# A change to a kernel

A Trainium2 kernel in Tile for eight cores. Each change is traced through the code before it is run; then its result is given, and at the end why.

## The inputs

From the reference program:

~~~python
kernel_name = 'mk_metaformer_d1_conv_nhwc256_r2_0e5ce5'
~~~

The reference program's inputs, by name, type and shape, before any split over the cores:

~~~text
x: bfloat16 [1, 192, 192, 128]
L0_conv_l_pair: bfloat16 [1, 192, 192, 128]
L0_conv_protein_pair: bfloat16 [1, 192, 192, 128]
L0_conv_inter_pair: bfloat16 [1, 192, 192, 128]
L0_conv_z_mask: bfloat16 [1, 192, 192]
L0_conv_ln_g: bfloat16 [128]
L0_conv_ln_b: bfloat16 [128]
L0_conv_lnc_g: bfloat16 [64]
L0_conv_lnc_b: bfloat16 [64]
L0_conv_Wg1: bfloat16 [128, 64]
L0_conv_bg1: bfloat16 [64]
L0_conv_Wg2: bfloat16 [128, 64]
L0_conv_bg2: bfloat16 [64]
L0_conv_Wg3: bfloat16 [128, 64]
L0_conv_bg3: bfloat16 [64]
L0_conv_W1: bfloat16 [128, 64]
L0_conv_b1: bfloat16 [64]
L0_conv_W2: bfloat16 [128, 64]
L0_conv_b2: bfloat16 [64]
L0_conv_W3: bfloat16 [128, 64]
L0_conv_b3: bfloat16 [64]
L0_conv_Wend: bfloat16 [128, 128]
L0_conv_bend: bfloat16 [128]
L0_conv_Wsum: bfloat16 [64, 128]
L0_conv_bsum: bfloat16 [128]
L0_ffn_Wr: bfloat16 [128, 8]
L0_ffn_br: bfloat16 [8]
L0_ffn_W1: bfloat16 [8, 128, 256]
L0_ffn_b1: bfloat16 [8, 256]
L0_ffn_W2: bfloat16 [8, 256, 128]
L0_ffn_b2: bfloat16 [8, 128]
L0_ffn_gamma: bfloat16 [128]
L0_ffn_beta: bfloat16 [128]
~~~

## The kernel

This version passes the check below. Parts that the changes do not touch are left out, as marked.

~~~python
import concourse.bass as bass
import concourse.tile as tile
from concourse import mybir
from concourse.libnrt import PhysicalAddress, logical_to_physical_core_id
from concourse.kernels.custom_comms.operand import get_peer_info
from concourse.masks import make_identity
A = mybir.ActivationFunctionType
ALU = mybir.AluOpType
AX = mybir.AxisListType
BF = mybir.dt.bfloat16
F32 = mybir.dt.float32
I32 = mybir.dt.int32
RG = [list(range(8))]
MAGIC = float(0x5F3759DF)
NTOK = 192 * 192
CAP = 5760.0
def input_shard_spec():
    s = ("core_a", "core_b", "hbm")
    return {
        "x": (None, s, None, None),
        "L0_conv_inter_pair": (None, s, None, None),
        "L0_conv_z_mask": (None, s, None),
        "L0_conv_l_pair": (None, None, s, None),
        "L0_conv_protein_pair": (None, None, s, None),
    }
def kernel(tc, ins, outs):
    nc = tc.nc
    V, S, P, T, SP = nc.vector, nc.scalar, nc.gpsimd, nc.tensor, nc.sync
    out = outs[0]
    pieces = [[(0, 0, 2)], [(0, 2, 6)], [(1, 0, 4)], [(1, 4, 6), (2, 0, 2)], [(2, 2, 6)], [(3, 0, 4)],
              [(3, 4, 6), (4, 0, 2)], [(4, 2, 6)], [(5, 0, 4)], [(5, 4, 6)]]
# ... lines 32 to 34 left out
    ):
        mm_cm = tc.psum_pool(name="mm", bufs=3)
        mmp = mm_cm.__enter__()
        wk = tc.sbuf_pool(name="work", bufs=2)
        wk_cm, wk = wk, wk.__enter__()
        sm_cm = tc.psum_pool(name="small", bufs=1)
        smp = sm_cm.__enter__()
        bank = smp.tile([128, 512], F32, name="bank")
        bank_bc = bank[:, 0:384].bitcast(BF)
        bank_st = bank[:, 384:456].rearrange("p (a s) -> p a s", s=2)
        def mm(n=128, name="mm"):
            return mmp.tile([128, 2, 512], F32, name=name, tag="mm")
        ones = cst.tile([128, 128], BF, name="ones")
# ... lines 48 to 51 left out
        ident = cst.tile([128, 128], BF, name="ident")
# ... lines 53 to 57 left out
        def load_row(v, u, nm):
            t = big.tile([128, 2, 6, 128], BF, name=nm, offset=[32768, 96832, 99904][u])
            SP.dma_start(
                out=t[:], in_=v[1536 * u:1536 * u + 1536, :].rearrange("(h p a) c -> p h a c", h=2, p=128)
            )
            return t
        def load_col(v, u, nm, perm):
            t = wk.tile([96, 2, 8, 128], BF, name=nm, tag="nat", bufs=4)
            if perm:
                for hi in range(2):
                    SP.dma_start(out=t[:, hi], in_=v[:, 8 * u:8 * u + 8, :].rearrange(
                        "(a h b) k c -> h a b k c", h=2, b=4)[hi])
                return t
            SP.dma_start(out=t[:], in_=v[:, 8 * u:8 * u + 8, :].rearrange("(i p) k c -> p i k c", p=96))
            return t
        ET = mybir.EngineType
        x_nat = []
        for u in range(3):
            t = wk.tile([128, 2, 6, 128], BF, name=f"x_nat{u}", tag="nat", bufs=4)
# ... lines 77 to 81 left out
        wraw = big.tile([128, 512], BF, name="wraw", offset=53760)
        w_order = ["Wg1", "W1", "Wg2", "W2", "Wg3", "W3", "Wend"]
        def load_w(n, eng):
            w = ins["L0_conv_" + n]
            pos = 64 * w_order.index(n)
            eng.dma_start(out=wraw[:, pos:pos + w.shape[1]], in_=w[:, :])
        for n in w_order[4:]:
            load_w(n, S)
        bt = cst.tile([8, 128], BF, name="bt")
        gt = cst.tile([4, 128], BF, name="gt")
# ... lines 92 to 102 left out
        inv = cst.tile([128, 1], BF, name="inv")
        V.memset(inv[:], 1.0 / 128)
        ind2 = cst.tile([128, 2], BF, name="ind2")
# ... lines 106 to 108 left out
        warm = cst.tile([128, 8], F32, name="warm")
        S.activation(warm[:, 0:1], inv[:], A.Sigmoid)
        cmat = cst.tile([128, 128], BF, name="cmat")
        V.tensor_scalar(cmat[:], ident[:], 1.0 / 128, None, ALU.subtract)
        cmat64 = cst.tile([64, 64], BF, name="cmat64")
        V.tensor_scalar(cmat64[:], ident[0:64, 0:64], 1.0 / 64, None, ALU.subtract)
        def tr_tile(name, big_slot=False):
            if big_slot:
                return mm(name=name)[:, 0, :].bitcast(BF)
            return smp.tile([128, 1024], BF, name=name, tag="tr", bufs=1)[:]
        lncol = cst.tile([128, 4], F32, name="lncol")
        lnb = cst.tile([128, 2], BF, name="lnb")
        wscl = big.tile([128, 512], BF, name="wscl", offset=54784)
        wc = cst.tile([128, 512], BF, name="wc")
        colb = cst.tile([128, 8], F32, name="colb")
        wss = cst.tile([64, 128], BF, name="wss")
        wsc = cst.tile([128, 128], BF, name="wsc")
        wsraw = cst.tile([64, 128], BF, name="wsraw")
        m_hc = big.tile([128, 3, 768], BF, name="m_hc", offset=49152)
        def load_masks():
            SP.dma_start(out=wsraw[:], in_=ins["L0_conv_Wsum"][:, :])
            for h in range(2):
                SP.dma_start(
                    out=m_hc[64 * h:64 * h + 64],
                    in_=ins["L0_conv_z_mask"][:, :, :].rearrange(
                        "b (u h k) s -> h b u (k s)", u=3, h=2)[h].to_broadcast([64, 3, 768]))
        def prep_a():
            pc = mm(name="pc")[:, 0, :]
            T.matmul(pc[:, 0:4], gt[:], ident[0:4, 0:4], start=True, stop=True)
            V.tensor_copy(lncol[:, 0:2], pc[:, 0:2])
            V.tensor_copy(lncol[0:64, 2:4], pc[0:64, 2:4])
            V.tensor_copy(lnb[:, 0:1], pc[:, 1:2])
            V.tensor_copy(lnb[0:64, 1:2], pc[0:64, 3:4])
            V.tensor_scalar(wscl[:], wraw[:], lncol[:, 0:1], 0.375, ALU.mult, ALU.mult)
            V.tensor_scalar(wss[:], wsraw[:], lncol[0:64, 2:3], None, ALU.mult)
        def prep_b():
            pw = mm(name="pw")
            T.matmul(pw[:, 0, :], cmat[:], wscl[:], start=True, stop=True)
            for h in range(2):
                T.matmul(pw[64 * h:64 * h + 64, 1, 0:128], cmat64[:], wss[:], start=True, stop=True)
            V.tensor_copy(wc[:], pw[:, 0, :])
            V.tensor_copy(wsc[:], pw[:, 1, 0:128])
        def prep_c():
            pm = mm(name="pb")
            pb = pm[:, 0, :]
            T.matmul(pb[:, 0:8], bt[:], ident[0:8, 0:8], start=True, stop=False)
            for j in range(6):
                for h in range(2):
                    T.matmul(pb[64 * h:64 * h + 64, j:j + 1], wraw[:, 64 * j:64 * j + 64], lnb[:, 0:1],
                             start=False, stop=False)
            T.matmul(pb[:, 6:7], wraw[:, 384:512], lnb[:, 0:1], start=False, stop=False)
            T.matmul(pb[:, 7:8], wsraw[:], lnb[0:64, 1:2], start=False, stop=True)
            V.tensor_copy(colb[:], pb[:, 0:8])
        def newton_steps(m, e2, n, dst, eps, gain=1.0):
            m2 = wk.tile([128, 64], F32, name="nwm2", tag="nwm2", bufs=2)[:, :n]
            v = wk.tile([128, 64], F32, name="nwv", tag="nwv", bufs=3)[:, :n]
            y = wk.tile([128, 64], F32, name="nwy", tag="nwy", bufs=2)[:, :n]
            t = wk.tile([128, 64], F32, name="nwt", tag="nwt", bufs=2)[:, :n]
            w = wk.tile([128, 64], F32, name="nww", tag="nww", bufs=2)[:, :n]
            return [
                lambda: S.activation(m2, m, A.Square),
                lambda: V.scalar_tensor_tensor(v, e2, eps, m2, ALU.add, ALU.subtract),
            ] + rsqrt_steps(v, y, t, w, dst, gain)
        def rsqrt_steps(v, y, t, w, dst, gain=1.0):
            steps = [
                lambda: V.tensor_scalar(y.bitcast(I32), v.bitcast(I32), -0.5, MAGIC, ALU.mult, ALU.add),
                lambda: V.scalar_tensor_tensor(t, y, 1.0, y, ALU.mult, ALU.mult),
                lambda: V.tensor_tensor(t, t, v, ALU.mult),
                lambda: V.scalar_tensor_tensor(w, t, -10.0 / 3, t, ALU.add, ALU.mult),
            ]
            if gain == 1.0:
                return steps + [lambda: V.scalar_tensor_tensor(dst, w, 5.0, y, ALU.add, ALU.mult)]
            return steps + [lambda: V.tensor_scalar(w, w, 5.0, gain, ALU.add, ALU.mult),
                            lambda: V.tensor_tensor(dst, w, y, ALU.mult)]
        def rstd_act(m, e2, n, dst, eps):
            m2 = wk.tile([128, 64], F32, name="nwm2", tag="nwm2", bufs=2)[:, :n]
            v = wk.tile([128, 64], F32, name="nwv", tag="nwv", bufs=3)[:, :n]
            S.activation(m2, m, A.Square)
            V.scalar_tensor_tensor(v, e2, eps, m2, ALU.add, ALU.subtract)
            S.activation(m2, v, A.Sqrt)
            with nc.allow_low_precision(reason="the factor is used in bf16"):
                V.reciprocal(dst, m2)
        GX = (1.0 + 1e-5) ** -0.5
        EX = 1e-11 / (1.0 + 1e-5)
        def bcast(rs, h, name, spare=False):
            bc = tr_tile(name)[:, 0:768] if spare else bank_bc
            for a in range(6):
                T.transpose(bc[:, 128 * a:128 * a + 128], rs[:, h, a:a + 1].to_broadcast([128, 128]), ident[:])
            return bc
        queue = []
        values = []
        def main_op():
            if queue:
                queue.pop(0)()
        def gate(xs, gi, vi, dst, at=False):
            G = mm(name="G")
# ... lines 205 to 209 left out
            sg = wk.tile([128, 2, 384], BF, name="sg", tag="sg", bufs=3)
            S.activation(sg[:], G[:, :, 0:384], A.Sigmoid, bias=colb[:, gi:gi + 1])
            def value():
                W = mm(name="Vv")
# ... lines 214 to 227 left out
        d_ab1 = big.tile([96, 2, 8, 192], BF, name="d_ab1", offset=0)
        d_ab2 = big.tile([96, 2, 8, 192], BF, name="d_ab2", offset=6144)
        d_pp = big.tile([96, 2, 8, 192], BF, name="d_pp", offset=12288)
        d_lp = big.tile([96, 2, 8, 192], BF, name="d_lp", offset=18432)
        recv = big.tile([128, 12, 192], BF, name="recv", offset=73728)
        ssum = big.tile([9, 8], F32, name="ssum", offset=96768)
        shared = [d_ab1, d_ab2, d_pp, d_lp, recv, ssum]
        with tc.collective(replica_groups=RG, shared_outs=[t[:] for t in shared], sems=7) as cc:
            sems = cc.sems
            xraw = big.tile([128, 6, 768], BF, name="xraw", offset=78336)
            xs_x = big.tile([128, 24 * 192], BF, name="xs_x", offset=58368)
            s_ab1 = wk.tile([128, 3, 768], BF, name="s_ab1", tag="s_gate", bufs=2)
            s_ab2 = big.tile([128, 3, 768], BF, name="s_ab2", offset=24576)
            abip = big.tile([128, 3, 768], BF, name="abip", offset=67584)
            gm = big.tile([128, 6, 768], BF, name="gm", offset=87552)
            s_g = {"ab1": s_ab1}
            nats, raws, rss, xss, sts, items, later = {}, {}, {}, {}, {}, [], []
            def load(t, u):
                if t == 0:
                    return x_nat[u]
                return load_col((lpv, ppv)[t - 1], u, f"nat{t}_{u}", t == 2)
            def stage_a(i):
# ... lines 250 to 259 left out
                if t == 3:
                    if h == 0:
                        xss[t, u] = wk.tile([128, 1536], BF, name="xs_i", tag="nat", bufs=4)[:]
# ... lines 263 to 265 left out
                else:
                    raw = xraw[:, 2 * u + h] if t == 0 else wk.tile([128, 768], BF, name="rawc", tag="rawc", bufs=13)[:]
# ... lines 268 to 276 left out
            def warm_tr(tr, n):
                for k in range(n):
                    T.transpose(tr[:, 768 + 128 * (k % 2):896 + 128 * (k % 2)], ident[:], ident[:])
            nops, pops, lazy = [], [], []
            def natural_ops():
                s6 = wk.tile([128, 36, 6], F32, name="ns6", tag="ns6", bufs=1)
                d, w, v, y, t, rs = [wk.tile([128, 36], F32, name=m, tag=m, bufs=1) for m in
                                     ("nsd", "nsw", "nsv", "nsy", "nst", "nsr")]
                def col(c):
                    return nats[3, c // 12][:, c // 6 % 2, c % 6]
# ... lines 287 to 298 left out
            def natural(i):
                for ops, n in ((nops, slot_n.get(i, 0)), (pops, int(i in (16, 17, 18)))):
                    for f in ops[:n]:
                        f()
                    del ops[:n]
            sqs = {}
            def stage_sq(i):
                sqs[i] = wk.tile([128, 768], BF, name="sq", tag="sq", bufs=4)
                if i in (10, 12, 15, 17):
                    S.activation(sqs[i][:], raws[i], A.Square)
                elif i in (7, 9, 11, 13):
                    P.tensor_tensor(sqs[i][:], raws[i], raws[i], ALU.mult)
                else:
                    V.tensor_tensor(sqs[i][:], raws[i], raws[i], ALU.mult)
                for _ in range(4 if i < LAG else 1):
                    main_op()
            def stage_st(i):
# ... lines 316 to 322 left out
                if i % 6 == 5:
                    rss[t] = wk.tile([128, 6, 6], BF, name="rs", tag="rs", bufs=2)
# ... lines 325 to 330 left out
            def stage_b(i, late):
                t, u, h = i // 6, i % 6 // 2, i % 2
                while i % 6 == 0 and queue:
                    main_op()
                if h == 0:
                    xss[t, u] = (xs_x[:, 1536 * u:1536 * u + 1536] if t == 0 else
                                 wk.tile([128, 1536], BF, name="xs", tag="xs_c", bufs=2)[:])
                bc = bcast(rss[t], 2 * u + h, "bc", late and h == 1)
                V.tensor_tensor(xss[t, u][:, 768 * h:768 * h + 768], raws[i], bc, ALU.mult)
                main_op()
                if h == 1:
                    items.extend(stage_c(t, u))
            def send_units(dst, src, u, sem):
                n = 0
                for h in range(2):
                    n += cc.remote_dma_broadcast_einops(
                        dst[32 * u:32 * u + 32, h],
                        src[64 * h:64 * h + 64, u].rearrange("c (k n) -> c k n", k=4),
                        remote_sem=sem, rearrange="R (S c) k n -> S (R k) c n")
                return n
            tot = {1: 0, 2: 0, 0: 0}
            def g_ab1(u):
                ab1 = wk.tile([128, 768], BF, name="ab1", tag="ab1", bufs=2)
                gate(xss[0, u], 0, 1, ab1[:])
                def mask():
                    P.tensor_tensor(s_ab1[:, u], ab1[:], m_hc[:, u], ALU.mult)
                    tot[0] += send_units(d_ab1, s_ab1, u, sems[0])
                    if u == 2:
                        cc.wait_inc(sems[0], tot[0], acquire=[d_ab1[:]])
                later.append(mask)
            def g_ab2(u):
                ab2 = wk.tile([128, 768], BF, name="ab2", tag="ab1", bufs=2)
                gate(xss[0, u], 2, 3, ab2[:])
                def mask():
                    P.tensor_tensor(s_ab2[:, u], ab2[:], m_hc[:, u], ALU.mult)
                    if u == 2:
                        n = 0
                        for h in range(2):
                            n += cc.remote_dma_broadcast_einops(
                                d_ab2[:, h], s_ab2[64 * h:64 * h + 64].rearrange("c u (k n) -> c (u k) n", k=4),
                                remote_sem=sems[1], rearrange="R (S c) k n -> S (R k) c n")
                        cc.wait_inc(sems[1], n, acquire=[d_ab2[:]])
                later.append(mask)
            def g_col(t, u):
                if u == 0:
                    s_g[t] = wk.tile([128, 3, 768], BF, name=f"s_c{t}", tag="s_gate", bufs=2)
                dst, sem = (d_lp, sems[3]) if t == 1 else (d_pp, sems[2])
                gate(xss[t, u], 0 if t == 1 else 2, 1 if t == 1 else 3, s_g[t][:, u])
                def send():
                    if t == 2:
                        tot[t] += send_units(dst, s_g[t], u, sem)
                    elif u == 2:
                        for h in range(2):
                            tot[t] += cc.remote_dma_broadcast_einops(
                                dst[:, h], s_g[t][64 * h:64 * h + 64].rearrange("c u (k n) -> c (u k) n", k=4),
                                remote_sem=sem, rearrange="R (S c) k n -> S (R k) c n")
                    if u == 2:
                        cc.wait_inc(sem, tot[t], acquire=[dst[:]])
                later.append(send)
            def g_ab3(u):
                ab3 = wk.tile([128, 768], BF, name="ab3", tag="ab1", bufs=2)
                gate(xss[0, u], 4, 5, ab3[:])
                later.append(lambda: P.tensor_tensor(abip[:, u], ab3[:], m_hc[:, u], ALU.mult))
            def g_ip(u):
                gip = wk.tile([128, 768], BF, name="gip", tag="gip", bufs=2)
                gate(xss[3, u], 0, 1, gip[:], True)
                later.append(lambda: P.tensor_tensor(abip[:, u], abip[:, u], gip[:], ALU.mult))
            def g_e(b):
                E = mm(name="E")
                for j in range(2):
                    c0 = 768 * b + 384 * j
                    T.matmul(E[:, j, 0:384], wc[:, 384:512], xs_x[:, c0:c0 + 384], start=True, stop=True)
                S.activation(gm[:, b].rearrange("p (j n) -> p j n", j=2), E[:, :, 0:384], A.Sigmoid,
                             bias=colb[:, 6:7])
                lazy.append(lambda: P.tensor_tensor(gm[:, b], gm[:, b], maskB[:, 768 * b:768 * b + 768], ALU.mult))
            def stage_c(t, u):
                if t == 0:
                    return [lambda: g_ab1(u), lambda: g_ab2(u)]
                if t == 3:
                    return [lambda: g_ip(u)]
                return [lambda: g_col(t, u)]
            neg = cst.tile([128, 9], BF, name="neg")
            pws = []
            def ffn_prep_a():
                V.memset(wr_raw[:, 8:9], 1.0 / 128)
                V.memset(neg[:], 0.0)
                V.memset(neg[:, 8:9], -1.0)
                P.iota(tie[:], pattern=[[1, 8]], base=0, channel_multiplier=0, allow_small_or_imprecise_dtypes=True)
                P.iota(iot[:], pattern=[[0, 1]], base=0, channel_multiplier=1, allow_small_or_imprecise_dtypes=True)
            def ffn_prep_b():
                pw1 = tr_tile("pw1").bitcast(F32)
                T.matmul(pw1[:, 0:16], b1raw[:], ident[0:16, 0:16], start=True, stop=True)
                T.matmul(pw1[0:9, 16:24], neg[:], wr_raw[:, 0:8], start=True, stop=False)
                T.matmul(pw1[0:9, 16:24], ident[0:8, 0:9], ident[0:8, 0:8], start=False, stop=True)
                T.matmul(pw1[:, 128:256], ones[0:1, :], rows2[:, 0:128], start=True, stop=True)
                T.matmul(pw1[:, 264:265], rows2[:, 128:256], ones[0:1, 0:1], start=True, stop=True)
                T.matmul(pw1[:, 256:264], ones[0:1, :], rows2[:, 256:264], start=True, stop=True)
                pws.append(pw1)
            def ffn_prep_c():
# ... lines 430 to 436 left out
                b2m = cst.tile([8, 1], F32, name="b2m")
# ... lines 438 to 441 left out
            def w1_prep(*qs):
                for q in qs:
                    pq = tr_tile("pq", q > 1).bitcast(F32)
                    T.matmul(pq, cmat[:], w1raw[:].rearrange("p e f -> p (e f)")[:, 512 * q:512 * q + 512],
                             start=True, stop=True)
                    (V.tensor_copy if q > 1 else S.copy)(w1c[:, 512 * q:512 * q + 512], pq)
            w1raw = w2raw = None
            def ffn_loads_a():
                SP.dma_start(out=maskB[:], in_=ins["L0_conv_z_mask"][:, :, :].rearrange("b r s -> b (r s)").to_broadcast([128, 4608]))
                SP.dma_start(out=b1raw[:], in_=ins["L0_ffn_b1"][:, :].rearrange("e (h f) -> (e h) f", h=2))
                SP.dma_start(out=b2raw[:], in_=ins["L0_ffn_b2"][:, :])
                SP.dma_start(out=wr_raw[:, 0:8], in_=ins["L0_ffn_Wr"][:, :])
                SP.dma_start(out=rows2[:, 0:128], in_=ins["L0_ffn_gamma"][:].unsqueeze(0))
                SP.dma_start(out=rows2[:, 128:256], in_=ins["L0_ffn_beta"][:].unsqueeze(0))
                SP.dma_start(out=rows2[:, 256:264], in_=ins["L0_ffn_br"][:].unsqueeze(0))
            def ffn_loads():
                nonlocal w1raw, w2raw
                w1raw = big.tile([128, 8, 256], BF, name="w1raw", offset=24576)
                SP.dma_start(out=w1raw[:], in_=ins["L0_ffn_W1"][:, :, :].rearrange("e d f -> d e f"))
                w2raw = big.tile([128, 8, 2, 128], BF, name="w2raw", offset=28672)
                SP.dma_start(out=w2raw[:], in_=ins["L0_ffn_W2"][:, :, :].rearrange("e (h f) d -> f e h d", h=2))
            b1raw = cst.tile([16, 128], BF, name="b1raw")
            b2raw = cst.tile([8, 128], BF, name="b2raw")
            wr_raw = cst.tile([128, 9], BF, name="wr_raw")
            rows2 = cst.tile([1, 264], BF, name="rows2")
            maskB = cst.tile([128, 24 * 192], BF, name="maskB")
            w1c = big.tile([128, 8 * 256], BF, name="w1c", offset=105472)
            w2c = big.tile([128, 16, 128], BF, name="w2c", offset=109568)
            tie = cst.tile([128, 8], F32, name="tie")
            iot = cst.tile([8, 1], F32, name="iot")
            b2c = cst.tile([8, 4, 128], BF, name="b2c")
            b1c = cst.tile([128, 16], F32, name="b1c")
            rmat = cst.tile([9, 8], F32, name="rmat")
            gammaB = cst.tile([128, 128], F32, name="gammaB")
            brB = cst.tile([128, 8], F32, name="brB")
            betac = cst.tile([128, 1], F32, name="betac")
            e_ab2 = big.tile([96, 2, 16, 96], BF, name="e_ab2", offset=36864)
            blk = big.tile([96, 2, 8, 192], BF, name="blk", offset=43008)
            w2mean = cst.tile([128, 16], F32, name="w2mean")
            def w2_mean(q):
                V.tensor_reduce(w2mean[:, 4 * q:4 * q + 4], w2raw[:].rearrange("p e h d -> p (e h) d")[:, 4 * q:4 * q + 4],
                                AX.X, ALU.add)
            def einsum(k):
                hi, cg = k // 2, k % 2
                B = mm(name="B")
                for cq in range(4):
                    c = 4 * cg + cq
                    o = B[0:96, cq // 2, (cq % 2) * 192:(cq % 2) * 192 + 192]
                    for hk in range(2):
                        T.matmul(o, e_ab2[:, hk, 2 * c + hi], d_lp[:, hk, c], start=hk == 0, stop=False)
                    for hk in range(2):
                        T.matmul(o, d_pp[:, hk, c, 96 * hi:96 * hi + 96], d_ab1[:, hk, c],
                                 start=False, stop=hk == 1)
                dst = blk[:, hi, 4 * cg:4 * cg + 4].rearrange("p (j c) n -> p j (c n)", j=2)
                S.copy(dst[:, 0], B[0:96, 0, 0:384])
                V.tensor_copy(dst[:, 1], B[0:96, 1, 0:384])
                if cg == 0:
                    return
                n = cc.remote_dma_broadcast_einops(recv[64 * hi:64 * hi + 64], blk[:, hi], remote_sem=sems[4 + hi],
                                                   rearrange="R (S i) c j -> S (R c) i j")
                if hi == 1:
                    for h in range(2):
                        cc.wait_inc(sems[4 + h], n, acquire=[recv[64 * h:64 * h + 64]])
            def ab2_in(q):
                sh, g = q // 2, q % 2
                tr = tr_tile("tre", True)
                for k in range(8):
                    c, hi = 4 * g + k // 2, k % 2
                    T.transpose(tr[0:96, 96 * k:96 * k + 96],
                                d_ab2[:, hi, c].rearrange("p (m s) -> p s m", s=2)[:, sh], ident[0:96, 0:96])
                dst = e_ab2[:, sh, 8 * g:8 * g + 8].rearrange("p f n -> p (f n)")
                S.copy(dst, tr[0:96, 0:768])
# ... lines 514 to 516 left out
            LAG = 11
# ... lines 518 to 520 left out
            for j in range(18):
                slot_st.setdefault(j + (3 if j < 9 else 2), []).append(j)
            slot_n = {3: 1, 4: 1, 5: 2, 6: 2, 7: 1, 8: 1, 9: 5, 10: 8, 11: 5, 12: 5, 13: 5, 14: 11, 15: 4, 16: 4, 17: 4, 18: 4, 19: 2}
            prep = {3: load_masks, 6: prep_a, 7: prep_b, 10: prep_c, 16: ffn_loads_a, 18: ffn_loads, 20: ffn_prep_a,
                    27: ffn_prep_b, 28: ffn_prep_c}
            order_cm = tc.manual_schedule(engines={ET.PE, ET.Activation, ET.DVE, ET.Pool, ET.SP})
            order_cm.__enter__()
            if True:
# ... lines 529 to 531 left out
                for n in w_order[:4]:
                    load_w(n, SP)
                i = 0
                natural_ops()
                while i < 33 or items or idle or later or queue or values or extra or lazy:
                    now, later = later, []
                    ready, items[:] = items[:], []
                    if i % 2 == 0 and 8 <= i + 6 < 18:
                        nats[(i + 6) // 6, (i + 6) % 6 // 2] = load((i + 6) // 6, (i + 6) % 6 // 2)
                    if i in (0, 2, 4):
# ... lines 542 to 549 left out
                    for f in now:
                        f()
                    if i >= 21 and lazy:
                        lazy.pop(0)()
                    natural(i)
# ... lines 555 to 559 left out
                    if ready:
                        ready.pop(0)()
                    elif idle and (0, 2) in xss and i > LAG + 6:
                        idle.pop(0)()
                    for j in slot_st.get(i, ()):
                        stage_st(j)
                    if 10 <= i < 18:
                        warm_tr(tr, {10: 22, 11: 8, 12: 8, 13: 8, 14: 8, 15: 6, 16: 4, 17: 3}[i])
                    if i >= 17 and extra:
                        extra.pop(0)()
                    if 29 <= i < 33:
# ... lines 571 to 586 left out
                P.tensor_tensor(w2c[:], w2raw[:].rearrange("p e h d -> p (e h) d"),
                                w2mean[:].unsqueeze(2).to_broadcast([128, 16, 128]), ALU.subtract)
            wk_cm.__exit__(None, None, None)
            wk_cm = tc.sbuf_pool(name="work2", bufs=2, reuse_waits="tile")
            wk = wk_cm.__enter__()
            x1, xs1, x1b = [None] * 6, [None] * 6, [None] * 6
            tb = smp.tile([128, 1024], BF, name="tb", tag="tr", bufs=1)
            lgt = tb[:].bitcast(F32)[0:9, 0:384]
            spare = tb[:].bitcast(F32)[:, 384:512]
            lsum = cst.tile([9, 1], F32, name="lsum")
            def busy_pe(n, src=None):
                for k in range(n):
                    T.matmul(spare, ones[:], (ident if src is None else src)[:, 0:128], start=True, stop=True)
            tl = {}
            def t_bs(u):
                Bs = wk.tile([128, 768], BF, name="Bs", tag="Bs", bufs=3)
                V.tensor_tensor(Bs[:], recv[:, 4 * u:4 * u + 4].rearrange("p i j -> p (i j)"), abip[:, u], ALU.add)
                tl["Bs", u] = Bs
            def t_bq(u):
                Bs = tl["Bs", u]
                Bq = wk.tile([128, 768], BF, name="Bq", tag="sq", bufs=3)
                if u != 1:
                    V.tensor_tensor(Bq[:], Bs[:], Bs[:], ALU.mult)
                else:
                    S.activation(Bq[:], Bs[:], A.Square)
                tl["Bq", u] = Bq
            def t_st(u):
                Bs, Bq = tl["Bs", u], tl["Bq", u]
                st = bank[:, 384 + 24 * u:408 + 24 * u].rearrange("p (s a h) -> p s a h", s=2, h=2)
                for a in range(6):
                    T.matmul(st[:, 0, a, :], Bs[:, 128 * a:128 * a + 128], ind2[:], start=True, stop=True)
                    T.matmul(st[:, 1, a, :], Bq[:, 128 * a:128 * a + 128], ind2[:], start=True, stop=True)
            def t_r1(u0, u1, between=()):
                n = u1 - u0
                st = bank[:, 384 + 24 * u0:384 + 24 * u1].rearrange("p (u s a) -> p u s a", u=n, s=2)
                rbm, m2, v = [wk.tile([128, n, 12], t, name=f"{m}{u0}", bufs=1)
                              for m, t in (("rbm", BF), ("rm2", F32), ("rv", F32))]
                S.activation(m2[:], st[:, :, 0], A.Square)
                V.scalar_tensor_tensor(v[:], st[:, :, 1], 1e-5, m2[:], ALU.add, ALU.subtract)
                for g, *b in between:
                    g(*b)
# ... lines 628 to 632 left out
            def t_bn(*units):
                bcs = mm(name="bcB")
                for k, u in enumerate(units):
                    rbm, bc = tl["rbm", u], bcs[:, k, :].bitcast(BF)[:, 0:768]
                    for a in range(6):
                        for h in range(2):
                            T.transpose(bc[64 * h:64 * h + 64, 128 * a:128 * a + 128],
                                        rbm[:, a, h:h + 1].to_broadcast([128, 64]), ident[:])
                for k, u in enumerate(units):
                    tl["bc", u] = bcs[:, k, :].bitcast(BF)[:, 0:768]
            def t_bnv(u):
                Bn = wk.tile([128, 768], BF, name="Bn", tag="Bn", bufs=3)
                V.tensor_tensor(Bn[:], tl["Bs", u][:], tl["bc", u], ALU.mult)
                tl["Bn", u] = Bn
            def t_p2(u, h):
                hs = slice(64 * h, 64 * h + 64)
                P2 = mm(name="P2")
                for j in range(2):
                    T.matmul(P2[:, j, 0:384], wsc[hs], tl["Bn", u][hs, 384 * j:384 * j + 384], start=True, stop=True)
                t1 = wk.tile([128, 768], BF, name="t1", tag="t1", bufs=3)
                S.activation(t1[:].rearrange("p (j n) -> p j n", j=2), P2[:, :, 0:384], A.Identity,
                             bias=colb[:, 7:8])
                tl["t", u, h] = t1
            def t_x1(u, h):
                b = 2 * u + h
                tmp = wk.tile([128, 768], BF, name="tmp", tag="tmp", bufs=2)
                V.tensor_tensor(tmp[:], tl["t", u, h][:], gm[:, b], ALU.mult)
                x1[b] = wk.tile([128, 768], BF, name=f"x1_{b}", bufs=1)
                V.tensor_tensor(x1[b][:], tmp[:], xraw[:, b], ALU.add)
            def t_sq(u, h):
                sq1 = wk.tile([128, 768], BF, name="sq1", tag="sq", bufs=3)
                S.activation(sq1[:], x1[2 * u + h][:], A.Square)
                tl["sq", u, h] = sq1
            def t_st2(u, h):
                b = 2 * u + h
                if h == 0:
                    tl["st2", u] = bank[:, 456 + 24 * (u % 2):480 + 24 * (u % 2)].rearrange("p (a s) -> p a s", s=2)
                st2 = tl["st2", u]
                for a in range(6):
                    T.matmul(st2[:, 6 * h + a, 0:1], x1[b][:, 128 * a:128 * a + 128], inv[:], start=True, stop=True)
                    T.matmul(st2[:, 6 * h + a, 1:2], tl["sq", u, h][:, 128 * a:128 * a + 128], inv[:], start=True, stop=True)
            def t_r2(u):
                st2 = tl["st2", u]
                r1 = wk.tile([128, 2, 6], BF, name="r1", tag="rs", bufs=3)
                rstd_act(st2[:, :, 0], st2[:, :, 1], 12, r1[:].rearrange("p h a -> p (h a)"), 1e-5)
                tl["r", u] = r1
            def t_xs(u):
                bcs = mm(name="bcB")
                for h in range(2):
                    bc1 = bcs[:, h, :].bitcast(BF)[:, 0:768]
                    for a in range(6):
                        T.transpose(bc1[:, 128 * a:128 * a + 128], tl["r", u][:, h, a:a + 1].to_broadcast([128, 128]), ident[:])
                for h in range(2):
                    b = 2 * u + h
                    xs1[b] = wk.tile([128, 768], BF, name=f"xs1_{b}", bufs=1)
                    V.tensor_tensor(xs1[b][:], x1[b][:], bcs[:, h, :].bitcast(BF)[:, 0:768], ALU.mult)
            def t_lg(b):
                for j in range(12):
                    T.matmul(lgt[:, 64 * b:64 * b + 64], wr_raw[:], xs1[b][:, 64 * j:64 * j + 64],
                             start=j == 0, stop=j == 11)
            def x1_tr(b):
                Xp = mm(name="Xp")[:, 0, :].bitcast(BF)
                for q in range(6):
                    T.transpose(Xp[:, 128 * q:128 * q + 128], tl["x1e", b][:].rearrange("p (t a) -> p a t", a=6)[:, q], ident[:])
                tl["Xp", b] = Xp
            def x1_ev(b, cp):
                x1b[b] = wk.tile([128, 768], BF, name=f"x1b{b}", bufs=1)
                cp(x1b[b][:], tl["Xp", b][:, 0:768])
            def x1_out(b):
                x1_tr(b)
                x1_ev(b, S.copy)
            def x1_beta(b, eng):
                x1e = wk.tile([128, 768], BF, name="x1e", tag="x1e", bufs=5)
                eng.tensor_scalar(x1e[:], x1[b][:], betac[:, 0:1], None, ALU.add)
                tl["x1e", b] = x1e
            def t_busy(n):
                for k in range(n):
                    T.matmul(pz[:, 0, 0:128], ones[:], ident[:], start=True, stop=True)
            def exp_table():
                S.activation(warm[0:9, 2:3], warm[0:9, 0:1], A.Exp, scale=0.0)
# ... lines 713 to 721 left out
            ]:
                f(*a)
            V.tensor_reduce(lsum[:], lgt, AX.X, ALU.add)
            n = cc.remote_dma_broadcast_einops(ssum[:], lsum[:], remote_sem=sems[6], repeat="R p c -> S p (R c)")
            cc.wait_inc(sems[6], n, acquire=[ssum[:]])
# ... lines 727 to 729 left out
            stot = cst.tile([9, 1], F32, name="stot")
            V.tensor_reduce(stot[:], ssum[:], AX.X, ALU.add)
            lg = bank[:, 480:488]
            busy_pe(12)
            T.matmul(lg, stot[:].to_broadcast([9, 128]), rmat[:], start=True, stop=True)
            sm = cst.tile([128, 64], F32, name="sm")
            lgs = sm[:, 0:8]
            V.tensor_tensor(lgs, lg, brB[:], ALU.add)
            mx8 = sm[:, 8:16]
            rw = sm[:, 16:24]
            mxx = cst.tile([128, 1], F32, name="mxx")
            V.tensor_reduce(mxx[:], lgs, AX.X, ALU.max, negate=True)
            ss = cst.tile([128, 2], F32, name="ss")
            S.activation(rw, lgs, A.Exp, bias=mxx[:], accum_out=ss[:, 0:1])
            for b in range(3, 6):
                x1_tr(b)
# ... lines 746 to 750 left out
            idx = cst.tile([128, 8], mybir.dt.uint32, name="idx")
            V.max_index(out=idx[:], in_max=mx8, in_values=rw)
            tw = cst.tile([128, 8], F32, name="tw")
            V.tensor_scalar(tw[:, 0:1], mx8[:, 0:1], -1.0, None, ALU.mult)
            S.activation(sm[:, 48:56], mx8, A.Exp, bias=tw[:, 0:1], accum_out=tw[:, 1:2])
            x1_ev(4, V.tensor_copy)
            V.reciprocal(tw[:, 4:5], tw[:, 1:2])
            V.tensor_tensor(tw[:, 5:6], sm[:, 49:50], sm[:, 48:49], ALU.subtract)
            S.activation(tw[:, 6:7], tw[:, 5:6], A.Exp, scale=tw[:, 4:5])
            x1_ev(5, V.tensor_copy)
            V.tensor_scalar(tw[:, 7:8], tw[:, 6:7], 1.0, None, ALU.add)
            V.reciprocal(tw[:, 2:3], tw[:, 7:8])
            V.tensor_tensor(tw[:, 3:4], tw[:, 6:7], tw[:, 2:3], ALU.mult)
# ... lines 764 to 767 left out
            w1s = cst.tile([128, 2, 256], BF, name="w1s")
            w2s = cst.tile([128, 2, 256], BF, name="w2s")
            b1s = cst.tile([128, 2, 2], F32, name="b1s")
# ... lines 771 to 775 left out
            idf = cst.tile([128, 2], F32, name="idf")
            V.tensor_copy(idf[:], idx[:, 0:2])
            wd2 = cst.tile([8, 2], F32, name="wd2")
            for k in range(2):
                V.tensor_scalar(wd2[:, k:k + 1], iot[:], idf[0:8, k:k + 1], tw[0:8, 2 + k:3 + k], ALU.is_equal, ALU.mult)
            wd = cst.tile([8, 1], BF, name="wd")
            V.tensor_tensor(wd[:], wd2[:, 0:1], wd2[:, 1:2], ALU.add)
            es = [V.value_load(idx[0:1, k:k + 1], min_val=0, max_val=7) for k in range(2)]
            for k, e in enumerate(es):
# ... lines 785 to 789 left out
            pf = h_cm.__enter__().tile([128, 4096], F32, name="pf")
            ot = [big.tile([128, 6, 128], BF, name=f"ot{b}", offset=78336 + 1536 * b) for b in range(6)]
            w1f = w1s[:].rearrange("p k f -> p (k f)")
            w2f = w2s[:].rearrange("p k f -> p (k f)")
            b1f = b1s[:].rearrange("p k h -> p (k h)")
            hts, us, fin = {}, {}, {}
            hn = 0
            def width(k):
                return sum(q1 - q0 for _, q0, q1 in pieces[k])
            def hidden(k, f):
                nonlocal hn
                n = 128 * width(k)
                H = pf[:, 512 * (hn % 3):512 * (hn % 3) + n]
                hn += 1
                o = 0
                for b, q0, q1 in pieces[k]:
                    xv1 = xs1[b][:].rearrange("p (t a) -> p a t", a=6)[:, q0:q1]
                    T.matmul(H[:, o:o + 128 * (q1 - q0)], w1f[:, 128 * f:128 * f + 128], xv1, start=True, stop=True)
                    o += 128 * (q1 - q0)
                ht = wk.tile([128, 4, 128], BF, name=f"ht{f}", tag=f"ht{f}", bufs=3)
                S.activation(ht[:].rearrange("p a t -> p (a t)")[:, 0:n], H, A.Gelu, bias=b1f[:, f:f + 1])
                hts[k, f] = ht
            def second(k, lo, hi):
                n = width(k)
                U = pf[:, 1536 + 512 * (k % 4):2048 + 512 * (k % 4)].rearrange("p (a c) -> p a c", c=128)
                us[k] = U
                cols = [(b, q) for b, q0, q1 in pieces[k] for q in range(q0, q1)]
                for a in range(lo, hi):
                    if a == 0:
                        T.matmul(U[:, 0:n], wd[:].to_broadcast([8, 128]), b2c[:, 0:n], start=True, stop=False)
                    b, q = cols[a]
                    T.matmul(U[:, a], xs1[b][:].rearrange("p (t a) -> p a t", a=6)[:, q], cmat[:], start=False, stop=False)
                    for f in range(4):
                        T.matmul(U[:, a], hts[k, f][:, a], w2f[:, 128 * f:128 * f + 128], start=False,
                                 stop=f == 3 and a == n - 1)
            groups = [[0], [1], [2], [3], [4], [5], [6], [7], [8, 9]]
            place = {k: (g, sum(width(m) for m in ks if m < k)) for g, ks in enumerate(groups) for k in ks}
            s6s = {}
            def stats(k):
                g, o = place[k]
                if o == 0:
                    s6s[g] = wk.tile([128, 8, 6], F32, name="s6", tag="s6", bufs=2)
                return [lambda a=a: V.bn_stats(s6s[g][:, o + a], us[k][:, a]) for a in range(width(k))]
            def chain(g):
                nq, s6 = sum(width(k) for k in groups[g]), s6s[g]
                d = wk.tile([128, 16], F32, name="dd", tag="dd", bufs=2)
                v, y, t, w = [wk.tile([128, 64], F32, name=m, tag=m, bufs=2)[:, :nq] for m in ("fv", "fy", "ft", "fw")]
                rf = wk.tile([128, 8], F32, name="rf", tag="rf", bufs=3)
                for k in groups[g]:
                    fin[k] = rf[:, place[k][1]:]
                return [
                    lambda: V.scalar_tensor_tensor(d[:, 0:nq], s6[:, 0:nq, 1], -128.0, s6[:, 0:nq, 4], ALU.mult, ALU.mult),
                    lambda: V.scalar_tensor_tensor(d[:, 8:8 + nq], s6[:, 0:nq, 2], 128 * 1e-5, s6[:, 0:nq, 5], ALU.add, ALU.add),
                    lambda: V.tensor_tensor(v, d[:, 0:nq], d[:, 8:8 + nq], ALU.add),
                ] + rsqrt_steps(v, y, t, w, rf[:, 0:nq])
            def final(k):
                z = wk.tile([128, 4, 128], BF, name="z", tag="z", bufs=2)
                ops = [
                    lambda a=a: V.scalar_tensor_tensor(z[:, a], us[k][:, a], fin[k][:, a:a + 1], gammaB[:], ALU.mult, ALU.mult)
                    for a in range(width(k))
                ]
                o = 0
                for b, q0, q1 in pieces[k]:
                    ops.append(lambda b=b, q0=q0, q1=q1, o=o: V.tensor_tensor(
                        ot[b][:, q0:q1], z[:, o:o + q1 - q0], x1b[b][:].rearrange("p (a c) -> p a c", c=128)[:, q0:q1], ALU.add))
                    o += q1 - q0
                return ops
            def run(*lists):
                lists = [list(x) for x in lists]
                while any(lists):
                    for x in lists:
                        if x:
                            x.pop(0)()
            def layer_norm(k):
                run(stats(k))
                if k == 0:
                    run(chain(0))
                    run(final(0))
                elif k == 1:
                    run(chain(1))
                elif k < 8:
                    run(chain(k), final(k - 1))
                elif k == 9:
                    run(chain(8), final(7))
                    run(final(8))
                    run(final(9))
            if True:
                def idle_pe(n):
                    for j in range(n):
                        T.matmul(pf[:, 3584:3712], ones[:], ident[:], start=True, stop=True)
                for k in range(len(pieces) + 1):
                    nq = width(k - 1) if k else 0
                    for f in range(4):
                        if k < len(pieces):
                            hidden(k, f)
                        idle_pe({(0, 1): 4, (0, 3): 4}.get((k, f), 0))
                        if k == 1 and f == 2:
                            second(0, 0, nq)
                        if f and k > 1:
                            second(k - 1, (f - 1) * nq // 3, f * nq // 3)
                    if k:
                        layer_norm(k - 1)
            order_cm.__exit__(None, None, None)
        alls = [big.tile([128, 8, 768], BF, name=f"all{k}", offset=12288 * k) for k in range(6)]
        with tc.collective(replica_groups=RG, shared_outs=[t[:] for t in alls], sems=len(pieces)) as cc:
            gsem = cc.sems
            ov = out[:, :, :, :].rearrange("b (r v) s c -> (b r) (v s c)", v=24).rearrange(
                "r (w p n) -> w p r n", w=6, p=128)
            for arm in tc.SwitchCoreId([mybir.EngineType.Pool, mybir.EngineType.SP], n=128):
                r = arm.logical % 8
                t0 = arm.logical - r
                def core(q):
                    return PhysicalAddress.from_phys(logical_to_physical_core_id(t0 + q, arm.node_id_4),
                                                     node_id=arm.node_id_4)
                if r != 0:
                    dst = core(0)
                    mask = get_peer_info(arm.pa, dst).peer_dma_mask
                    for k, segs in enumerate(pieces):
                        for b, q0, q1 in segs:
                            cc.remote_dma(alls[b][:, r, 128 * q0:128 * q1], ot[b][:, q0:q1].rearrange("p a c -> p (a c)"),
                                          remote_sem=gsem[k], pid=dst.pnc,
                                          routing_id=dst.rid, dma_engine_mask=mask)
                else:
                    cc.wait_entry_barrier(synchronizes=[])
                    n = 0
                    for q in range(1, 8):
                        n += bin(get_peer_info(core(q), arm.pa).peer_dma_mask).count("1")
                    for k, segs in enumerate(pieces):
                        cc.wait_inc(gsem[k], n * len(segs), acquire=[alls[b][:, :, 128 * q0:128 * q1] for b, q0, q1 in segs])
                        for b, q0, q1 in segs:
                            SP.dma_start(out=ov[b][:, 0, 128 * q0:128 * q1], in_=ot[b][:, q0:q1].rearrange("p a c -> p (a c)"))
                            SP.dma_start(out=ov[b][:, 1:8, 128 * q0:128 * q1], in_=alls[b][:, 1:8, 128 * q0:128 * q1])
        h_cm.__exit__(None, None, None)
        wk_cm.__exit__(None, None, None)
~~~

## The check

Each version is built for the chip and then run in the instruction-level simulator with its race detector on. The run must end, and the outputs must be finite and agree with the reference within bounds. A version can fail by a data race, a semaphore race, a deadlock, NaN or inf, wrong values, a read of memory that it has not written, or a refusal by the build. The simulator fills memory that was never written with NaN and refuses most reads of bytes that still belong to an earlier tile. Tile gives a tile its slot at its first write; tiles of one tag take their slots in the order in which the code first writes them, while other ready work may be reordered; a deadlock over slots is found when the kernel is built.

## Change 1, to the kernel above

~~~diff
--- before.py
+++ after.py
@@ -793,7 +793,8 @@
             w2f = w2s[:].rearrange("p k f -> p (k f)")
             b1f = b1s[:].rearrange("p k h -> p (k h)")
             hts, us, fin = {}, {}, {}
-            hn = 0
+            hn, late = 0, None
+            junk = wk.tile([128, 128], BF, name="junk", bufs=1)
             def width(k):
                 return sum(q1 - q0 for _, q0, q1 in pieces[k])
             def hidden(k, f):
@@ -810,26 +811,34 @@
                 S.activation(ht[:].rearrange("p a t -> p (a t)")[:, 0:n], H, A.Gelu, bias=b1f[:, f:f + 1])
                 hts[k, f] = ht
             def second(k, lo, hi):
-                n = width(k)
                 U = pf[:, 1536 + 512 * (k % 4):2048 + 512 * (k % 4)].rearrange("p (a c) -> p a c", c=128)
                 us[k] = U
                 cols = [(b, q) for b, q0, q1 in pieces[k] for q in range(q0, q1)]
                 for a in range(lo, hi):
-                    if a == 0:
-                        T.matmul(U[:, 0:n], wd[:].to_broadcast([8, 128]), b2c[:, 0:n], start=True, stop=False)
                     b, q = cols[a]
+                    T.matmul(U[:, a], wd[:].to_broadcast([8, 128]), b2c[:, a], start=True, stop=False)
                     T.matmul(U[:, a], xs1[b][:].rearrange("p (t a) -> p a t", a=6)[:, q], cmat[:], start=False, stop=False)
                     for f in range(4):
-                        T.matmul(U[:, a], hts[k, f][:, a], w2f[:, 128 * f:128 * f + 128], start=False,
-                                 stop=f == 3 and a == n - 1)
+                        T.matmul(U[:, a], hts[k, f][:, a], w2f[:, 128 * f:128 * f + 128], start=False, stop=f == 3)
             groups = [[0], [1], [2], [3], [4], [5], [6], [7], [8, 9]]
             place = {k: (g, sum(width(m) for m in ks if m < k)) for g, ks in enumerate(groups) for k in ks}
             s6s = {}
+            shared = [0 if g == 0 else 2 if g < 8 else 3 for g in range(len(groups))]
+            sqs = {}
+            def squares(k, lo, hi):
+                g, o = place[k]
+                for a in range(lo, hi):
+                    if o + a >= shared[g]:
+                        break
+                    if o + a == 0:
+                        sqs[g] = wk.tile([128, 4], F32, name="sq4", tag="sq4", bufs=3)
+                    S.activation(junk[:], us[k][:, a], A.Square, accum_out=sqs[g][:, o + a:o + a + 1])
             def stats(k):
                 g, o = place[k]
                 if o == 0:
                     s6s[g] = wk.tile([128, 8, 6], F32, name="s6", tag="s6", bufs=2)
-                return [lambda a=a: V.bn_stats(s6s[g][:, o + a], us[k][:, a]) for a in range(width(k))]
+                return [lambda a=a: V.bn_stats(s6s[g][:, o + a], us[k][:, a]) for a in range(width(k))
+                        if o + a >= shared[g]]
             def chain(g):
                 nq, s6 = sum(width(k) for k in groups[g]), s6s[g]
                 d = wk.tile([128, 16], F32, name="dd", tag="dd", bufs=2)
@@ -837,10 +846,12 @@
                 rf = wk.tile([128, 8], F32, name="rf", tag="rf", bufs=3)
                 for k in groups[g]:
                     fin[k] = rf[:, place[k][1]:]
+                m = shared[g]
                 return [
-                    lambda: V.scalar_tensor_tensor(d[:, 0:nq], s6[:, 0:nq, 1], -128.0, s6[:, 0:nq, 4], ALU.mult, ALU.mult),
-                    lambda: V.scalar_tensor_tensor(d[:, 8:8 + nq], s6[:, 0:nq, 2], 128 * 1e-5, s6[:, 0:nq, 5], ALU.add, ALU.add),
-                    lambda: V.tensor_tensor(v, d[:, 0:nq], d[:, 8:8 + nq], ALU.add),
+                    lambda: V.scalar_tensor_tensor(d[:, m:nq], s6[:, m:nq, 1], -128.0, s6[:, m:nq, 4], ALU.mult, ALU.mult),
+                    lambda: V.scalar_tensor_tensor(d[:, 8 + m:8 + nq], s6[:, m:nq, 2], 128 * 1e-5, s6[:, m:nq, 5], ALU.add, ALU.add),
+                ] + ([lambda: V.tensor_scalar(v[:, 0:m], sqs[g][:, 0:m], 128 * 1e-5, None, ALU.add)] if m else []) + [
+                    lambda: V.tensor_tensor(v[:, m:nq], d[:, m:nq], d[:, 8 + m:8 + nq], ALU.add),
                 ] + rsqrt_steps(v, y, t, w, rf[:, 0:nq])
             def final(k):
                 z = wk.tile([128, 4, 128], BF, name="z", tag="z", bufs=2)
@@ -861,14 +872,17 @@
                         if x:
                             x.pop(0)()
             def layer_norm(k):
+                nonlocal late
                 run(stats(k))
                 if k == 0:
                     run(chain(0))
                     run(final(0))
                 elif k == 1:
                     run(chain(1))
+                    late = final(1)
+                    run(late[:2])
                 elif k < 8:
-                    run(chain(k), final(k - 1))
+                    run(chain(k), late[2:] if k == 2 else final(k - 1))
                 elif k == 9:
                     run(chain(8), final(7))
                     run(final(8))
@@ -887,6 +901,8 @@
                             second(0, 0, nq)
                         if f and k > 1:
                             second(k - 1, (f - 1) * nq // 3, f * nq // 3)
+                        if f > 1 and k > 1:
+                            squares(k - 1, f - 2, 4 if f == 3 else 1)
                     if k:
                         layer_norm(k - 1)
             order_cm.__exit__(None, None, None)
@@ -915,9 +931,10 @@
                     for q in range(1, 8):
                         n += bin(get_peer_info(core(q), arm.pa).peer_dma_mask).count("1")
                     for k, segs in enumerate(pieces):
+                        for b, q0, q1 in segs:
+                            SP.dma_start(out=ov[b][:, 0, 128 * q0:128 * q1], in_=ot[b][:, q0:q1].rearrange("p a c -> p (a c)"))
                         cc.wait_inc(gsem[k], n * len(segs), acquire=[alls[b][:, :, 128 * q0:128 * q1] for b, q0, q1 in segs])
                         for b, q0, q1 in segs:
-                            SP.dma_start(out=ov[b][:, 0, 128 * q0:128 * q1], in_=ot[b][:, q0:q1].rearrange("p a c -> p (a c)"))
                             SP.dma_start(out=ov[b][:, 1:8, 128 * q0:128 * q1], in_=alls[b][:, 1:8, 128 * q0:128 * q1])
         h_cm.__exit__(None, None, None)
         wk_cm.__exit__(None, None, None)
~~~

### Trace

1. The diff, in order.
 - `hn, late = 0, None`; new tile `junk` [128,128] BF in `wk`, bufs=1.
 - `second`: the bias matmul becomes one per column, `start=True` each time, with `stop=f == 3` per column (PSUM banks 3 to 6 of `pf`).
 - `shared`, `sqs` rebound; new `squares` (ACT reads U, `accum_out` into new tag `sq4`, bufs=3); `stats` skips columns below `shared[g]`.
 - `chain`: `s6`, `d` and `v` split at m.
 - `layer_norm`: the first two operations of `final(1)` move forward.
 - The loop calls `squares` at f = 2 and 3.
 - Output: the local DMAs of `ot` move in front of `cc.wait_inc`.

2. Names. `shared` formerly listed the collective's buffers, but `shared_outs=[t[:] for t in shared]` was evaluated when that `with` was entered. `sqs` is read by `stage_sq`, whose last call lies in the earlier `while` loop. `late` is bound in `kernel`, so `nonlocal late` is legal; the `late` of `stage_b` is a parameter. In `chain`, the `m` of the tile comprehension is local to it, and the lambdas take `m = shared[g]`. No name reaches the wrong object.

3. Does `start=True` per column destroy neighbours in the bank? U for k=1 is at 1536+512 = 2048, which is bank 4; the four columns of 128 fp32 fill its 2 KiB. The Trainium skill's PSUM page says a first matmul clears the written bits of the whole bank over the quadrants, not the data. Column 0 runs bias (start), `cmat`, then four `w2f` matmuls; only then does column 1 start. After column 1's start, nothing accumulates into column 0 again, so its cleared bits do no harm. The same holds for 1 to 2 and 2 to 3. Groups are opened one at a time, even across f: f=1 does column 0, f=2 column 1, f=3 columns 2 and 3 (nq=4: bounds 0,1,2,4). The H matmuls in between go to banks 0 to 2, and `idle_pe` at 3584 to bank 7. The sums survive.

4. Operands of the new bias matmul: `wd` broadcast to [8,128], `b2c[:, a]` [8,128], output `U[:, a]` [128,128]. The old call used `b2c[:, 0:n]` against `U[:, 0:n]`, so index a meets the same slice. K = 8 on both sides. Equal values.

5. Do `squares` read columns that exist? Loop k=2: f=2 calls `squares(1, 0, 1)`, column 0, finished at f=1. f=3 calls `squares(1, 1, 4)`; column 1 was finished at f=2, and at a=2 `o + a >= shared[g]` breaks (shared[1]=2). Loop k=9: piece 8, shared 3: column 0 at f=2; columns 1 and 2 at f=3, after `second(8, 2, 4)` was issued; break at 3. Loop k=10: piece 9 has o=4, and 4 >= 3 breaks before any access, so `sqs` needs no new entry. Loop k=1 makes no call, and shared[0]=0 agrees. Every read follows its matmuls in program order, and Tile sees the read after write.

6. Could ACT read bank 4 while PE writes columns 2 and 3 of it, a collision? `squares(1, 0, 1)` is issued between `second` at f=2 and `second` at f=3. Tile's tracker serializes two engines on one bank within one tensor, and `pf` is one tensor. So PE's column 2 waits for ACT's read of column 0, and that read waits for column 1's matmuls. The VectorE `bn_stats` of columns 2 and 3 comes after `squares` in program order and is likewise serialized against ACT's read. No unordered pair remains.

7. Can these waits form a cycle under the fixed order? ACT at k=2: Gelu f=2, Square column 0, Gelu f=3, Square column 1. PE: H f=2, columns for f=2, H f=3, columns for f=3. Gelu f=3 needs H f=3, issued before the PE instruction that waits for Square column 0. The Square at f=3 waits for columns 2 and 3, which need `hts[1, f]` from the previous trip. Every edge goes backwards in program order. The `sq4` slot of group 4 waits for readers of group 1 in `chain(1)`, long before. `junk` has one slot, one tile, and ACT alone writes it; no reader exists. No cycle appears.

8. Who writes each statistic? For g=1: m=2, `bn_stats` fills `s6` 2 and 3, and the chain reads `s6[:, 2:4]`, `d[:, 2:4]`, `d[:, 10:12]`; `sqs` 0 and 1 are written and read as 0:2. `v[:, 0:2]` and `v[:, 2:4]` are both written before `rsqrt_steps`. For g=8: nq=6, m=3; `s6` 3 comes from piece 8, 4 and 5 from piece 9; `sq4` 0 to 2 are filled; `d[:, 3:6]` and `d[:, 11:14]` fit 16. For g=0, m=0 drops the extra step and leaves whole ranges. Nothing unwritten is read.

9. Is the new `v` the same quantity? The old sum is M2_even + M2_odd - 128·mean_even·mean_odd + 128·1e-5. With zero mean, mean_odd = -mean_even, and this equals the sum of squares plus 128·1e-5. The old formula relies on that, as does `final`, which subtracts no mean; `cmat`, the subtraction of `w2mean` and that of `b2m` in `b2c` supply it. The new path gives sum of squares + 128·1e-5: same scale. `accum_out` is an F32 column, and the ScalarE page states that fp32 results are added along the free dimension; only `junk` is bf16. Values agree apart from rounding.

10. `late`: `final(1)` has four `z` operations and one add. Two run after `chain(1)` wrote `rf`, the rest with `chain(2)`, and `final(2)` starts at k=3. `z` first-write order stays 0, 1, 2 on two slots; `rf` has three. `us[1]` in bank 4 is not overwritten until `second(5)`, at loop k=6. Closed.

11. Output: SP stores `ot[b]` to row 0 before the wait. `ot` is written by VectorE in `final`, and Tile orders the DMA after it; the `alls` stores stay behind `wait_inc`, and they write rows 1 to 7, disjoint from row 0. The senders' arms do not depend on core 0's store. Semaphore totals `n * len(segs)` are untouched.

12. Space: growth is 256 bytes for `junk` plus three tiny slots per partition; the pool's total cannot be formed because lines are left out. ACT may read PSUM fp32 and write SBUF, and VectorE's `tensor_scalar` on SBUF F32 is ordinary.

13. The riskiest new access is ACT's Square of one column while PE fills the rest of that bank. It is closed by bank-level serialization within `pf`, and by `stop=f == 3` ending each column before the next one's start. No fault followed from any step, so the forecast is a pass; what remains is unseen space and simulator detail.

Verdict before the run: it passes the check (chance of passing: 87 in 100).

### Result

The version passed the check.

## Why change 1 passed

A near version read memory that it had not written, or went out of bounds:

~~~text
concourse.bass_interp.WorkerFailure: Worker process crashed during simulation: 1 (exit code 1), 2 (exit code 1), 3 (exit code 1), 4 (exit code 1), 5 (exit code 1), 6 (exit code 1), 7 (exit code 1), 8 (exit code 1)
Worker 1 raised RuntimeError: Attempt to read data for sbuf tensor sq4_2881 (id: 362) accessed memory that's partially uninitialized
(The other workers' errors are in this exception's `raised`, and on stderr.)
~~~

From that version to this one:

~~~diff
--- before.py
+++ after.py
@@ -903,5 +903,5 @@
                             second(k - 1, (f - 1) * nq // 3, f * nq // 3)
                         if f > 1 and k > 1:
-                            squares(k - 1, f - 2, 3 if k == len(pieces) and f == 3 else f - 1)
+                            squares(k - 1, f - 2, 4 if f == 3 else 1)
                     if k:
                         layer_norm(k - 1)
~~~

The weak place is the agreement between the columns `squares` fills and those `chain` reads. `chain(g)` reads `sqs[g][:, 0:m]` with m = `shared[g]`: 0 for group 0, 2 for groups 1 to 7, 3 for group 8. `bn_stats` skips exactly those columns, so ACT must write each one.

`squares(k - 1, f - 2, 4 if f == 3 else 1)` gives column 0 at f = 2 and offers 1 to 3 at f = 3. `if o + a >= shared[g]` cuts the latter to column 1, or to 1 and 2 for group 8.

The near version's bound was `3 if k == len(pieces) and f == 3 else f - 1`. At f = 3 that covers only column 1 unless k is 10. But k = 10 handles piece 9, whose offset in group 8 is 4, so the break ends it at once. Group 8's first columns belong to piece 8, at k = 9, where column 2 was skipped. `tensor_scalar` in `chain(8)` then read `sqs[8][:, 0:3]` with column 2 unwritten. The message names a `sq4` tile as "partially uninitialized"; that it is group 8's follows from the code, since groups 1 to 7 are complete there. The rule comes from the check: no read of unwritten memory.

The trace in hindsight. The forecast was right. Steps 5 and 8 decided it: group 8 writes columns 0 to 2 at loop k = 9, and "`sq4` 0 to 2 are filled" before `chain(8)` reads three columns. Step 13 ranks the bank sharing riskiest; the near run shows column coverage also breaks.

Step 9 rests partly on left-out lines: the preparation of `b2c` and `w2s` is not printed, so the zero mean that makes the sum of squares equal the old expression is only partly visible. The old expression needs the same zero mean, and the pass agrees with it for these inputs. The pass also settles step 12's open space total for the build. It settles nothing about the chip.

To carry over. When statistics for some columns move to another engine, list for each group, the odd-sized last one included, which loop trip writes each column, and compare that with the slice the consumer reads.
